# A change to a kernel

A Trainium2 kernel in Tile for eight cores. Each change is traced through the code before it is run; then its result is given, and at the end why.

## The inputs

From the reference program:

~~~python
kernel_name = 'mk_decoder_preln_d1_seqx_r8_ea71b9'
~~~

The reference program's inputs, by name, type and shape, before any split over the cores:

~~~text
x: bfloat16 [16, 128, 256]
fside_S2_0: bfloat16 [128]
ctx_2048: bfloat16 [16, 128, 256]
L0_attn_Wq: bfloat16 [256, 256]
L0_attn_bq: bfloat16 [256]
L0_attn_Wk: bfloat16 [256, 256]
L0_attn_bk: bfloat16 [256]
L0_attn_Wv: bfloat16 [256, 256]
L0_attn_bv: bfloat16 [256]
L0_attn_Wo: bfloat16 [256, 256]
L0_attn_bo: bfloat16 [256]
L0_xattn_k: bfloat16 [16, 256]
L0_ffn_gate_w: bfloat16 [16, 256]
L0_ffn_expert_gate_up: bfloat16 [16, 352, 256]
L0_ffn_expert_down: bfloat16 [16, 256, 176]
L0_ffn_shared_gate_up: bfloat16 [1408, 256]
L0_ffn_shared_down: bfloat16 [256, 704]
L0_ffn_shared_gate_vec: bfloat16 [1, 256]
~~~

## The kernel

This version passes the check below.

~~~python
import contextlib
import numpy as np
import ml_dtypes
import concourse.bass as bass
import concourse.tile as tile
from concourse import mybir
BF = mybir.dt.bfloat16
F32 = mybir.dt.float32
ALU = mybir.AluOpType
ACT = mybir.ActivationFunctionType
AX = mybir.AxisListType
P = 128
NEG = -1.0e30
NCH = 28
def input_shard_spec():
    return {
        "x": (("core_a", "core_b", "hbm"), None, None),
        "ctx_2048": (("core_a", "core_b", "hbm"), None, None),
        "L0_ffn_expert_gate_up": (("core_a", "core_b", "hbm"), None, None),
        "L0_ffn_expert_down": (None, ("core_a", "core_b", "hbm"), None),
        "L0_ffn_shared_gate_up": (("core_a", "core_b", "hbm"), None),
        "L0_ffn_shared_down": (("core_a", "core_b", "hbm"), None),
    }
def _consts():
    bf = ml_dtypes.bfloat16
    d = {}
    e = np.arange(P)
    theta = 10000.0 ** (-(2.0 * ((e % 16) // 2)) / 16.0)
    ang = theta[:, None] * np.arange(P)[None, :]
    cos, sin = np.cos(ang), np.sin(ang)
    sgn = np.where(e % 2 == 0, -1.0, 1.0)[:, None]
    hm = (e[:, None] // 16 == np.arange(8)[None, :]) * 0.25
    d["rope"] = np.concatenate([cos, sgn * sin, hm], axis=1).astype(np.float32)
    ident = np.eye(P)
    mask = np.where(e[None, :] > e[:, None], NEG, 0.0)
    blk = (e[:, None] // 8 == e[None, :] // 8).astype(np.float32)
    row0 = np.zeros((P, P))
    row0[0] = 1.0
    es = np.zeros((P, P))
    es[e // 8, e] = 1.0
    d["bfc"] = np.concatenate([ident, mask, row0, blk, ident[::-1], es], axis=1).astype(bf)
    return d
def kernel(tc: tile.TileContext, ins: dict, outs: list) -> None:
    nc = tc.nc
    V, S, G, T = nc.vector, nc.scalar, nc.gpsimd, nc.tensor
    SP = nc.sync
    out = outs[0]
    C = _consts()
    cd = {k: nc.inline_tensor(v, name="cst_" + k) for k, v in C.items()}
    with contextlib.ExitStack() as st:
        cp = st.enter_context(tc.sbuf_pool(name="const", bufs=1))
        wk = st.enter_context(tc.sbuf_pool(name="work", bufs=2))
        def ct(shape, dt, name):
            return cp.tile(shape, dt, name=name)
        bW = ct([P, 6, 256], BF, "bW")
        V.memset(bW[:, 0:2, :], 0.0)
        wz = ct([P, 512], BF, "wz")
        V.memset(wz[:], 0.0)
        warm = ct([P, 1], F32, "warm")
        V.memset(warm[:], 0.0)
        nhalf = ct([P, 1], F32, "nhalf")
        V.memset(nhalf[:], -0.5)
        S.activation(warm[:], warm[:], ACT.Exp)
        x_sb = ct([P, 2, 256], BF, "x_sb")
        Wqk = ct([P, 4, 2, 256], BF, "Wqk")
        bfc = ct([P, 768], BF, "bfc")
        Wvo = ct([P, 2, 2, 256], BF, "Wvo")
        rope = ct([P, 264], F32, "rope")
        gun = ct([88, 10, 256], BF, "gun")
        dnn = ct([32, 16 * 176 + 768], BF, "dnn")
        V.memset(dnn[:, 2816 + 704 :], 0.0)
        def wload(name):
            return ins["L0_attn_W" + name][:, :].rearrange("(k p) e -> p k e", p=P)
        SP.dma_start(out=x_sb[:, 0, :], in_=ins["x"][0, :, :])
        SP.dma_start(out=Wqk[:, 0], in_=wload("q"))
        SP.dma_start(out=bfc[:], in_=cd["bfc"][:, :])
        SP.dma_start(out=Wqk[:, 1], in_=wload("k"))
        SP.dma_start(out=rope[:], in_=cd["rope"][:, :])
        SP.dma_start(out=x_sb[:, 1, :], in_=ins["x"][1, :, :])
        SP.dma_start(out=gun[:, 2:10], in_=ins["L0_ffn_expert_gate_up"][:, :, :].rearrange("e (q p) h -> p (e q) h", p=88))
        SP.dma_start(out=gun[:, 0:2], in_=ins["L0_ffn_shared_gate_up"][:, :].rearrange("(q p) h -> p q h", p=88))
        SP.dma_start(out=dnn[:, 0:2816].rearrange("p (e i) -> p e i", e=16), in_=ins["L0_ffn_expert_down"][:, :, :].rearrange("e h i -> h e i"))
        SP.dma_start(out=dnn[:, 2816 : 2816 + 704], in_=ins["L0_ffn_shared_down"][:, :])
        SP.dma_start(out=Wvo[:, 0], in_=wload("v"))
        c_sb = ct([P, 2, 256], BF, "c_sb")
        SP.dma_start(out=c_sb[:], in_=ins["ctx_2048"][:, :, :].rearrange("b s e -> s b e"))
        SP.dma_start(out=Wvo[:, 1], in_=wload("o"))
        kpad = nc.dram_tensor("kpad", [16, 384], BF)
        kst = ct([16, 384], BF, "kst")
        toep = ct([P, 16, 256], BF, "toep")
        skip = ct([P, 1], BF, "skip")
        gwn = ct([P, 256], BF, "gwn")
        V.memset(kst[:, 256:384], 0.0)
        V.memset(gwn[:], 0.0)
        mygu = ct([P, 4 * 352], BF, "mygu")
        mysg = ct([P, 2 * 176], BF, "mysg")
        mywd = ct([P, NCH * 32], BF, "mywd")
        egT = ct([P, 4, 8, 352], BF, "egT")
        sgT = ct([P, 2, 1472], BF, "sgT")
        wdT = ct([P, 8, NCH, 32], BF, "wdT")
        V.memset(sgT[:, :, 1408:1472], 0.0)
        ident, maskn, row0, blk, flip = (bfc[:, i * P : (i + 1) * P] for i in range(5))
        esel = bfc[:, 640:768]
        hm = rope[:, 256:264]
        tabs = [rope[:, 0:P], rope[:, P : 2 * P]]
        mask4 = maskn.unsqueeze(1).broadcast_to([P, 4, P])
        ident4 = ident.unsqueeze(1).broadcast_to([P, 4, P])
        bd = ct([P, P], BF, "bd")
        mpad = [ct([P, P], BF, f"mpad{b}") for b in range(2)]
        cwpad = [ct([P, P], BF, f"cwpad{b}") for b in range(2)]
        vaug = [ct([P, 16, 17], BF, f"vaug{b}") for b in range(2)]
        for b in range(2):
            V.memset(mpad[b][:], 0.0)
            V.memset(cwpad[b][:], 0.0)
            V.memset(vaug[b][:], 1.0)
        cT = ct([P, 2, 2, P], BF, "cT")
        cTr = ct([P, 2, 2, P], BF, "cTr")
        cE = ct([P, 2, 2, 16, 8, 8], BF, "cE")
        gwT = ct([P, 2, 17], BF, "gwT")
        x1 = ct([P, 2, 256], F32, "x1")
        x2 = ct([P, 2, 256], F32, "x2")
        ob = [ct([P, 256], BF, f"ob{b}") for b in range(2)]
        every = [ct([P, 8, 256], BF, f"every{b}") for b in range(2)]
        kin = ct([16, 256], BF, "kin")
        ps = st.enter_context(tc.psum_pool(name="ps", bufs=1, reuse_waits="tile"))
        st.enter_context(tc.manual_schedule())
        def pst(shape, dt, tag):
            return ps.tile(shape, dt, name=tag, tag=tag, bufs={"s0": 3, "s1": 2, "pt": 2, "o": 1}[tag])
        def wt(shape, dt, tag, bufs=1):
            return wk.tile(shape, dt, name=tag, tag=tag, bufs=bufs)
        class Batch:
            def __init__(self, b):
                self.b = b
                self.s = f"s{b}"
            def wt(self, shape, dt, tag, bufs=1):
                return wt(shape, dt, f"{tag}_{self.b}", bufs)
            def ln_a(self, src, parts=(0, 1, 2)):
                if 0 in parts:
                    self.src = src
                    self.st6 = self.wt([P, 6], F32, "st6", 2)
                    V.bn_stats(self.st6[:], src)
                if 1 in parts:
                    self.mv = self.wt([P, 2], F32, "mv", 2)
                    V.bn_aggr(self.mv[:], self.st6[:])
                if 2 in parts:
                    ve = self.wt([P, 1], F32, "ve", 2)
                    V.tensor_scalar(ve[:], self.mv[:, 1:2], 1e-5, None, ALU.add)
                    self.rs = self.wt([P, 1], F32, "rs", 2)
                    G.tensor_tensor(self.rs[:], ve[:], nhalf[:], ALU.pow)
            def ln_b(self):
                self.xn = self.wt([P, 256], BF, "xn", 2)
                V.tensor_scalar(self.xn[:], self.src, self.mv[:, 0:1], self.rs[:, 0:1], ALU.subtract, ALU.mult)
            def flip2(self, src, copy=S.copy):
                tp = pst([P, 2, P], BF, "pt")
                for k in range(2):
                    T.transpose(tp[:, k, :], src[:, k * P : (k + 1) * P], ident)
                dst = self.wt([P, 2, P], BF, "tT", 2)
                copy(dst[:], tp[:])
                return dst
            def xnT(self, copy=S.copy):
                self.xT = self.flip2(self.xn, copy)
            def proj(self, rot, fs=(0, 1)):
                if fs[0] == 0:
                    self.pd = pst([P, 4, P], F32, self.s)
                dst = self.pd
                for f in fs:
                    for c in range(2):
                        cs = slice(c * P, (c + 1) * P)
                        o = dst[:, f * 2 + c, :]
                        for k in range(2):
                            T.matmul(o, lhsT=Wqk[:, rot * 2 + f, k, cs], rhs=self.xT[:, k, :], start=(k == 0), stop=False)
                        T.matmul(o, lhsT=bW[:, rot * 2 + f, cs], rhs=row0, start=False, stop=True)
                if rot:
                    self.pr = dst
                else:
                    self.pq = dst
            def projv(self):
                self.pv = pst([P, 256], F32, "pt")
                for k in range(2):
                    T.matmul(self.pv[:], lhsT=self.xT[:, k, :], rhs=Wvo[:, 0, k, :], start=(k == 0), stop=False)
                T.matmul(self.pv[:], lhsT=row0, rhs=bW[:, 4, :], start=False, stop=True)
            def rope1(self):
                self.t1 = self.wt([P, 4, P], BF, "t1")
                V.tensor_tensor(self.t1[:], self.pq[:], tabs[0].unsqueeze(1).broadcast_to([P, 4, P]), ALU.mult)
            def rope2(self, part):
                if part == 0:
                    self.t2 = self.wt([P, 4, P], BF, "t2")
                    V.tensor_tensor(self.t2[:], self.pr[:], tabs[1].unsqueeze(1).broadcast_to([P, 4, P]), ALU.mult)
                else:
                    self.qk = self.wt([P, 2, 2, P], BF, "qk")
                    V.tensor_tensor(
                        self.qk[:].rearrange("p f c s -> p (f c s)"),
                        self.t1[:].rearrange("p f s -> p (f s)"),
                        self.t2[:].rearrange("p f s -> p (f s)"),
                        ALU.add,
                    )
                    self.qbd = self.wt([P, 2, 8, P], BF, "qbd")
            def vcopy(self):
                S.copy(vaug[self.b][:, :, 0:16], self.pv[:].rearrange("p (h d) -> p h d", h=16))
            def heads(self, on_act, on_pool=(), which=range(8)):
                for h in which:
                    if h in on_act:
                        S.activation(self.qbd[:, :, h, :], self.qk[:, 0, :, :], ACT.Copy, scale=hm[:, h : h + 1])
                    else:
                        (G if h in on_pool else V).tensor_scalar(self.qbd[:, :, h, :], self.qk[:, 0, :, :], hm[:, h : h + 1], None, ALU.mult)
            def score(self, g, parts=(0, 1)):
                self.sas = getattr(self, "sas", {})
                if 0 in parts:
                    self.sas[g] = pst([P, 4, P], F32, self.s)
                    T.matmul(self.sas[g][:], lhsT=ident, rhs=mask4, start=True, stop=False)
                if 1 in parts:
                    for j in range(4):
                        h = g * 4 + j
                        T.matmul(self.sas[g][:, j, :], lhsT=self.qbd[:, h // 8, h % 8, :], rhs=self.qk[:, 1, h // 8, :], start=False, stop=(j == 3))
            def rowmax(self, g):
                V.tensor_reduce(mpad[self.b][:, g * 4 : g * 4 + 4], self.sas[g][:], AX.X, ALU.max, negate=True)
            def maxT(self):
                mps = pst([P, P], BF, "pt")
                T.transpose(mps[:], mpad[self.b][:], ident)
                self.mT = self.wt([P, P], BF, "mT")
                S.copy(self.mT[:], mps[:])
            def scoreT(self, g, parts=(0, 1)):
                self.sbs = getattr(self, "sbs", {})
                if 0 in parts:
                    self.sbs[g] = sb = pst([P, 4, P], F32, self.s if g < 2 else "s0")
                    c = g // 2
                    T.matmul(sb[:], lhsT=self.qk[:, 1, c, :], rhs=self.qbd[:, c, (g % 2) * 4 : (g % 2) * 4 + 4, :], start=True, stop=False)
                    if g == 3:
                        T.matmul(sb[:], lhsT=maskn, rhs=ident4, start=False, stop=False)
                if 1 in parts:
                    for j in range(4):
                        h = g * 4 + j
                        T.matmul(self.sbs[g][:, j, :], lhsT=ident[:, h : h + 1].broadcast_to([P, P]), rhs=self.mT[:], start=False, stop=(j == 3))
            def expo(self, g):
                ee = self.wt([P, 4, P], BF, "ee", 4)
                S.activation(ee[:], self.sbs[g][:], ACT.Exp)
                self.lastee = ee
                if g != 3:
                    em = self.wt([P, 4, P], BF, "em", 4)
                    G.affine_select(em[:], ee[:], [[0, 4], [1, P]], ALU.is_ge, 0.0, base=0, channel_multiplier=-1)
                    ee = em
                self.sbs[g] = ee
            def av(self, g):
                if g == 0:
                    self.o = pst([P, 16, 17], F32, "o")
                for j in range(4):
                    h = g * 4 + j
                    T.matmul(self.o[:, h, :], lhsT=self.sbs[g][:, j, :], rhs=vaug[self.b][:, h, :], start=True, stop=True)
            def norm(self):
                r = self.wt([P, 16, 1], F32, "r")
                V.reciprocal(r[:], self.o[:, :, 16:17])
                self.on = self.wt([P, 256], BF, "on")
                V.tensor_tensor(self.on[:].rearrange("p (h d) -> p h d", h=16), self.o[:, :, 0:16], r[:].broadcast_to([P, 16, 16]), ALU.mult)
            def onT(self, copy=S.copy):
                self.oT = self.flip2(self.on, copy)
            def wo(self):
                self.y = pst([P, 256], F32, "pt")
                for k in range(2):
                    T.matmul(self.y[:], lhsT=self.oT[:, k, :], rhs=Wvo[:, 1, k, :], start=(k == 0), stop=False)
                T.matmul(self.y[:], lhsT=row0, rhs=bW[:, 5, :], start=False, stop=True)
            def addx(self):
                V.tensor_tensor(x1[:, self.b, :], self.y[:], x_sb[:, self.b, :], ALU.add)
            def skipcv(self):
                self.cv = self.wt([P, 256], BF, "cv")
                G.tensor_tensor(self.cv[:], self.xn[:], c_sb[:, self.b, :], ALU.mult)
            def skipmm(self):
                self.hk = pst([P, 256], F32, "pt")
                T.matmul(self.hk[:], lhsT=bd[:], rhs=self.cv[:], start=True, stop=True)
            def skipadd(self):
                self.sk = self.wt([P, 256], F32, "sk")
                hs = self.wt([P, 256], F32, "hs")
                S.copy(hs[:], self.hk[:])
                G.tensor_tensor(self.sk[:], hs[:], c_sb[:, self.b, :], ALU.mult)
                G.tensor_tensor(self.sk[:], self.sk[:], x1[:, self.b, :], ALU.add)
            def kvmul(self, l, hh, eng=V):
                if l == hh == 0:
                    self.kv = self.wt([P, 2, 16, 8, 8], BF, "kv")
                    self.z = self.wt([P, 2, 16, 8, 8], BF, "z")
                    self.vT = self.xT[:].rearrange("p l (h i) -> p l h i", h=16)
                hs = slice(hh * 8, hh * 8 + 8)
                eng.tensor_tensor(self.kv[:, l, hs], self.vT[:, l, hs].unsqueeze(2).broadcast_to([P, 8, 8, 8]), cE[:, self.b, l, hs], ALU.mult)
            def conv(self, l, hh):
                yp = pst([P, 8, 8, 8], F32, self.s)
                kv = self.kv
                for h8 in range(8):
                    h = hh * 8 + h8
                    if l == 0:
                        T.matmul(yp[:, h8], lhsT=toep[:, h, P:256], rhs=kv[:, 0, h], start=True, stop=True)
                    else:
                        T.matmul(yp[:, h8], lhsT=toep[:, h, 0:P], rhs=kv[:, 0, h], start=True, stop=False)
                        T.matmul(yp[:, h8], lhsT=toep[:, h, P:256], rhs=kv[:, 1, h], start=False, stop=True)
                self.yps = getattr(self, "yps", {})
                self.yps[l, hh] = yp
            def evac(self, l, hh):
                ysb = self.wt([P, 8, 8, 8], BF, "ysb", 2)
                S.copy(ysb[:], self.yps[l, hh][:])
                self.yps[l, hh] = ysb
            def gate(self, l, hh):
                hs = slice(hh * 8, hh * 8 + 8)
                cTv = cTr[:, self.b, l, :].rearrange("p (h i) -> p h i", h=16)
                V.tensor_tensor(self.z[:, l, hs], self.yps[l, hh][:], cTv[:, hs].unsqueeze(2).broadcast_to([P, 8, 8, 8]), ALU.mult)
            def back(self, l):
                if l == 0:
                    self.hy = pst([P, 256], F32, self.s)
                for i in range(8):
                    T.matmul(
                        self.hy[:, l * P : (l + 1) * P],
                        lhsT=self.z[:, l, :, :, i].rearrange("p h j -> p (h j)"),
                        rhs=flip,
                        start=(i == 0),
                        stop=(i == 7),
                    )
            def addh(self):
                V.tensor_tensor(x2[:, self.b, :], self.sk[:], self.hy[:], ALU.add)
            def logits(self):
                rp = pst([P, 17], F32, "pt")
                for k in range(2):
                    T.matmul(rp[:], lhsT=self.xT[:, k, :], rhs=gwT[:, k, :], start=(k == 0), stop=(k == 1))
                self.rp = rp
            def top4(self):
                rp = self.rp
                m8 = self.wt([P, 8], F32, "m8")
                V.max(m8[:], rp[:, 0:16])
                nm = self.wt([P, 1], F32, "nm")
                V.tensor_scalar(nm[:], m8[:, 0:1], -0.5, None, ALU.mult)
                self.th = th = self.wt([P, 17], F32, "th")
                S.activation(th[:, 0:16], rp[:, 0:16], ACT.Tanh, bias=nm[:, 0:1], scale=0.5)
                S.activation(th[:, 16:17], rp[:, 16:17], ACT.Tanh, scale=0.5)
                self.m8 = m8
            def top(self):
                self.tk = self.wt([P, 16], F32, "top")
                V.tensor_scalar(self.tk[:], self.rp[:, 0:16], self.m8[:, 3:4], None, ALU.is_ge)
            def weigh(self, step):
                th = self.th
                if step == 0:
                    self.den = self.wt([P, 16], F32, "den")
                    V.tensor_scalar(self.den[:], th[:, 0:16], -1.0, 1.0, ALU.mult, ALU.add)
                elif step == 1:
                    V.reciprocal(self.den[:], self.den[:])
                elif step == 2:
                    V.tensor_tensor(self.den[:], self.den[:], self.tk[:], ALU.mult)
                elif step == 3:
                    self.ex = self.wt([P, 16], F32, "ex")
                    self.ssum = self.wt([P, 1], F32, "ssum")
                    V.scalar_tensor_tensor(self.ex[:], th[:, 0:16], 1.0, self.den[:], ALU.add, ALU.mult, accum_out=self.ssum[:])
                    self.sg = self.wt([P, 1], F32, "sg")
                    V.tensor_scalar(self.sg[:], th[:, 16:17], 0.5, 0.5, ALU.mult, ALU.add)
                elif step == 4:
                    V.reciprocal(self.ssum[:], self.ssum[:])
                else:
                    V.tensor_scalar(cwpad[self.b][:, 0:16], self.ex[:], self.ssum[:, 0:1], None, ALU.mult)
            def cwt(self):
                cps = pst([P, P], BF, "s1" if self.b else "pt")
                T.transpose(cps[:], cwpad[self.b][:], ident)
                self.cwT = self.wt([P, P], BF, "cwT")
                V.tensor_copy(self.cwT[:], cps[:])
            def cwb(self):
                cwps = pst([P, P], F32, "pt")
                T.matmul(cwps[:], lhsT=esel, rhs=self.cwT[:], start=True, stop=True)
                self.cwB = self.wt([P, P], BF, "cwB")
                V.tensor_copy(self.cwB[:], cwps[:])
            def gateup(self, it, halves=False):
                gu = pst([P, 2, 2, P], F32, "s1" if (it % 5 in (1, 3) if self.b else it in (3, 4)) else "s0")
                for g, j in ((0, 0), (1, 0), (0, 1), (1, 1)):
                    ch = it * 2 + j
                    for k in range(2):
                        if ch < 6:
                            w = sgT[:, k, g * 704 + ch * P : g * 704 + (ch + 1) * P]
                        else:
                            w = egf[:, k * 2 + g, bass.ds(ch - 6, P, step=22)]
                        T.matmul(gu[:, g, j, :], lhsT=w, rhs=self.xT[:, k, :], start=(k == 0), stop=(k == 1))
                s_ = self.wt([P, 2, P], BF, "s_", 6)
                for js in (slice(0, 1), slice(1, 2)) if halves else (slice(0, 2),):
                    S.activation(s_[:, js], gu[:, 0, js], ACT.Silu)
                self.gus = getattr(self, "gus", {})
                self.gus[it] = (s_, gu)
            def act(self, it, halves=False):
                s_, gu = self.gus[it]
                a_ = self.wt([P, 2, P], BF, "a_", 8)
                for js in (slice(0, 1), slice(1, 2)) if halves else (slice(0, 2),):
                    V.tensor_tensor(a_[:, js], s_[:, js], gu[:, 1, js], ALU.mult)
                self.gus[it] = a_
            def cwmul(self, it, eng=V):
                if it >= 3:
                    h_ = self.wt([P, 2, P], BF, "h_", 6)
                    eng.tensor_tensor(h_[:], self.gus[it][:], self.cwB[:].unsqueeze(1).broadcast_to([P, 2, P]), ALU.mult)
                    self.gus[it] = h_
            def down(self, it):
                if not hasattr(self, "acc"):
                    self.acc = pst([P, 2, 256], F32, "o")
                    self.accs = self.acc[:, 0, :] if self.b == 0 else pst([P, 256], F32, "pt")[:]
                for j in range(2):
                    ch = it * 2 + j
                    T.matmul(self.acc[:, 1, :] if it >= 3 else self.accs, lhsT=self.gus[it][:, j, :], rhs=wdT[:, :, ch, :], start=ch in (0, 6), stop=ch in (5, NCH - 1))
            def partial(self):
                self.fx = self.wt([P, 256], F32, "fx")
                if self.b == 0:
                    S.activation(self.fx[:], self.accs, ACT.Copy, scale=self.sg[:, 0:1])
                    G.tensor_tensor(self.fx[:], self.fx[:], x2[:, self.b, :], ALU.add)
                else:
                    V.tensor_tensor(self.fx[:], self.acc[:, 1, :], x2[:, self.b, :], ALU.add)
            def final(self):
                if self.b == 0:
                    V.tensor_tensor(ob[self.b][:], self.acc[:, 1, :], self.fx[:], ALU.add)
                else:
                    V.scalar_tensor_tensor(ob[self.b][:], self.accs, self.sg[:, 0:1], self.fx[:], ALU.mult, ALU.add)
            def send(self):
                b = self.b
                parts = (slice(0, P),) if b == 0 else (slice(0, 48), slice(48, 88), slice(88, P))
                with tc.collective(replica_groups=[list(range(8))], shared_outs=[every[b][:]], sems=len(parts)) as cc_:
                    for ps_, recv in zip(parts, cc_.sems):
                        cc_.remote_dma_broadcast_einops(every[b][ps_], ob[b][ps_], remote_sem=recv, repeat="R p f -> S p R f")
                    for ps_, recv in zip(parts, cc_.sems):
                        cc_.wait_inc(recv, 16, acquire=[every[b][ps_]])
                for ps_ in parts:
                    SP.dma_start(out=out[:, :, :].rearrange("(r b) s e -> b s r e", b=2)[b, ps_], in_=every[b][ps_])
        egf = egT[:].rearrange("p kg r x -> p kg (r x)")
        wtiles = {}
        def weights_pe():
            wp = pst([P, 8, P], BF, "s0")
            wq = pst([P, 8, P], BF, "s0")
            wtiles["gu"] = [t[:].rearrange("p a b -> p (a b)") for t in (wp, wq)]
            for k in range(2):
                for g in range(2):
                    for e in range(2):
                        for q in range(2):
                            n = g * 4 + e * 2 + q
                            T.transpose(wtiles["gu"][k][:, n * 88 : n * 88 + 88], gun[:, 2 + e * 4 + g * 2 + q, k * P : (k + 1) * P], ident[0:88, 0:88])
            wtiles["sg"] = ws = pst([P, 2, 2, 88], BF, "pt")
            for k in range(2):
                for q in range(2):
                    T.transpose(ws[:, k, q, :], gun[:, q, k * P : (k + 1) * P], ident[0:88, 0:88])
        def weights_pe2(cs):
            if cs[0] == 0:
                wtiles["wd"] = pst([P, NCH, 32], BF, "s0")
            wd = wtiles["wd"]
            for c in cs:
                src = dnn[:, 2816 + c * P : 2816 + (c + 1) * P] if c < 6 else dnn[:, bass.ds(c - 6, P, step=22)]
                T.transpose(wd[:, c, :], src, ident[0:32, 0:32])
        def weights_copy(which):
            if which < 2:
                S.copy(mygu[:, which * 704 : (which + 1) * 704], wtiles["gu"][which][:, 0:704])
            else:
                S.copy(mysg[:], wtiles["sg"][:].rearrange("p k q r -> p (k q r)"))
        def weights_copy2():
            S.copy(mywd[:], wtiles["wd"][:].rearrange("p c h -> p (c h)"))
        sending = tc.collective(replica_groups=[list(range(8))], shared_outs=[egT[:], sgT[:], wdT[:]], sems=3)
        def weights_send(which):
            if which == 0:
                wtiles["cc"] = sending.__enter__()
            cc_ = wtiles["cc"]
            a, b, c = cc_.sems
            if which == 0:
                cc_.remote_dma_broadcast_einops(
                    sgT[:, :, 0:1408].rearrange("p k (r x) -> p k r x", r=8), mysg[:].rearrange("p (k x) -> p k x", k=2), remote_sem=a, repeat="R p k x -> S p k R x"
                )
            elif which == 1:
                cc_.remote_dma_broadcast_einops(egT[:], mygu[:].rearrange("p (g x) -> p g x", g=4), remote_sem=b, repeat="R p g x -> S p g R x")
            else:
                cc_.remote_dma_broadcast_einops(wdT[:].rearrange("p r c h -> p r (c h)"), mywd[:], remote_sem=c, repeat="R p x -> S p R x")
                cc_.wait_inc(a, 16, acquire=[sgT[:]])
                cc_.wait_inc(b, 16, acquire=[egT[:]])
                cc_.wait_inc(c, 16, acquire=[wdT[:]])
                sending.__exit__(None, None, None)
        def swap_w(f):
            w0, w1 = (Wqk[:, f2].rearrange("p k (i two) -> p k i two", two=2) for f2 in (f, f + 2))
            for t_ in range(2):
                V.tensor_copy(w1[:, :, :, t_], w0[:, :, :, 1 - t_])
        def swap_b():
            bv = bW[0:1].rearrange("p f (i two) -> p f i two", two=2)
            for t_ in range(2):
                S.copy(bv[:, 2:4, :, t_], bv[:, 0:2, :, 1 - t_])
        def toeplitz():
            G.tensor_copy(kst[:, 0:256], kin[:, ::-1])
            SP.dma_start(out=kpad[:, :], in_=kst[:])
            SP.dma_start(out=skip[:], in_=ins["fside_S2_0"][:].unsqueeze(1))
            SP.dma_start(out=gwn[0:16, :], in_=ins["L0_ffn_gate_w"][:, :])
            SP.dma_start(out=gwn[16:17, :], in_=ins["L0_ffn_shared_gate_vec"][:, :])
            SP.dma_start(out=toep[:], in_=bass.AP(tensor=kpad[:, :].tensor, offset=0, ap=[[1, P], [384, 16], [1, 256]]))
        cts = {}
        def ctx1(b):
            cts[b] = tp = pst([P, 2, P], BF, "s0" if b else "pt")
            for k in range(2):
                T.transpose(tp[:, k, :], c_sb[:, b, k * P : (k + 1) * P], ident)
            S.copy(cT[:, b, :, :], tp[:])
        PE, COPY = 0, 1
        def ctx2(b, part):
            if part == PE:
                cts[b] = tr = pst([P, 2, P], F32, "pt")
                T.matmul(tr[:], lhsT=flip, rhs=cT[:, b, :, :], start=True, stop=True)
            else:
                S.copy(cTr[:, b, :, :], cts[b][:])
        def ctx3(b, l):
            cTv = cT[:, b, :, :].rearrange("p l (h j) -> p l h j", h=16)
            G.tensor_copy(cE[:, b, l, :, :, :], cTv[:, l, :, :].unsqueeze(3).broadcast_to([P, 16, 8, 8]))
        def rest(part):
            if part == PE:
                cts["gw"] = tp = pst([P, 2, P], BF, "s0")
                for k in range(2):
                    T.transpose(tp[:, k, :], gwn[:, k * P : (k + 1) * P], ident)
            else:
                V.tensor_scalar(bd[:], blk, skip[:, 0:1], None, ALU.mult)
                S.copy(gwT[:], cts["gw"][:, :, 0:17])
        A, B = Batch(0), Batch(1)
        def filler(n):
            fps = pst([P, 512], F32, "s0")
            for _ in range(n):
                T.matmul(fps[:], lhsT=wz[:, 0:P], rhs=wz[:], start=True, stop=True)
        filler(8)
        for f, name in ((0, "q"), (1, "k")):
            G.dma_start(out=bW[0:1, f, :], in_=ins["L0_attn_b" + name][:].unsqueeze(0))
        V.memset(bW[:, 4:6, :], 0.0)
        V.memset(bW[:, 2:4, :], 0.0)
        A.ln_a(x_sb[:, 0, :])
        G.dma_start(out=kin[:], in_=ins["L0_xattn_k"][:, :])
        swap_w(0)
        A.ln_b()
        A.xnT()
        swap_b()
        B.ln_a(x_sb[:, 1, :])
        swap_w(1)
        for f, name in ((4, "v"), (5, "o")):
            G.dma_start(out=bW[0:1, f, :], in_=ins["L0_attn_b" + name][:].unsqueeze(0))
        B.ln_b()
        A.proj(0)
        A.proj(1)
        B.xnT()
        A.rope1()
        A.rope2(0)
        A.rope2(1)
        toeplitz()
        B.proj(0)
        A.heads((1, 4, 6), (7,))
        A.score(0, (0,))
        A.score(2, (0,))
        A.score(1, (0,))
        A.score(0, (1,))
        A.score(2, (1,))
        A.rowmax(0)
        B.proj(1)
        A.score(1, (1,))
        A.rowmax(2)
        A.score(3)
        A.rowmax(1)
        A.projv()
        A.vcopy()
        A.scoreT(0, (0,))
        A.rowmax(3)
        A.scoreT(1, (0,))
        A.maxT()
        A.scoreT(2, (0,))
        A.scoreT(0, (1,))
        A.expo(0)
        B.rope1()
        A.scoreT(1, (1,))
        A.expo(1)
        B.rope2(0)
        A.scoreT(2, (1,))
        A.expo(2)
        B.rope2(1)
        A.scoreT(3)
        A.expo(3)
        B.heads(())
        weights_pe()
        ctx1(0)
        for g in range(4):
            A.av(g)
        weights_copy(2)
        weights_send(0)
        weights_copy(0)
        ctx3(0, 0)
        ctx2(0, PE)
        B.score(0)
        A.norm()
        B.rowmax(0)
        A.onT()
        weights_copy(1)
        weights_send(1)
        B.score(1)
        weights_pe2(range(0, 8))
        ctx2(0, COPY)
        B.rowmax(1)
        ctx3(0, 1)
        A.wo()
        ctx1(1)
        ctx2(1, PE)
        ctx2(1, COPY)
        B.score(2)
        A.addx()
        A.ln_a(x1[:, 0, :])
        weights_pe2(range(8, 28))
        weights_copy2()
        B.score(3)
        rest(PE)
        B.rowmax(2)
        A.ln_b()
        rest(COPY)
        A.xnT()
        filler(2)
        B.rowmax(3)
        A.skipcv()
        A.skipmm()
        B.maxT()
        weights_send(2)
        A.kvmul(0, 0)
        A.kvmul(0, 1)
        A.conv(0, 0)
        A.kvmul(1, 0)
        A.conv(0, 1)
        A.skipadd()
        A.evac(0, 1)
        A.kvmul(1, 1)
        A.conv(1, 0)
        A.gate(0, 0)
        A.evac(1, 0)
        A.conv(1, 1)
        B.scoreT(0)
        B.expo(0)
        A.gate(0, 1)
        A.gate(1, 0)
        B.scoreT(1)
        B.expo(1)
        A.back(0)
        A.gate(1, 1)
        A.back(1)
        A.addh()
        A.ln_a(x2[:, 0, :])
        B.scoreT(2)
        B.expo(2)
        B.scoreT(3)
        B.projv()
        B.expo(3)
        B.vcopy()
        S.activation(warm[:], B.lastee[:, 3, 0:1], ACT.Silu)
        ctx3(1, 0)
        filler(3)
        A.ln_b()
        A.xnT(V.tensor_copy)
        for g in range(4):
            B.av(g)
        filler(1)
        B.norm()
        ctx3(1, 1)
        A.logits()
        A.gateup(0)
        B.onT()
        A.top4()
        A.gateup(1)
        B.wo()
        A.gateup(2)
        A.act(0)
        A.top()
        A.weigh(0)
        A.weigh(1)
        A.act(1)
        B.addx()
        B.ln_a(x1[:, 1, :], (0,))
        A.gateup(3)
        A.weigh(2)
        B.ln_a(None, (1,))
        A.down(0)
        A.weigh(3)
        B.ln_a(None, (2,))
        A.gateup(4)
        A.weigh(4)
        A.act(2)
        A.weigh(5)
        A.gateup(5)
        A.down(1)
        B.ln_b()
        A.cwt()
        A.gateup(6)
        B.xnT()
        A.act(3)
        A.act(4)
        A.act(5)
        A.cwb()
        A.gateup(7)
        B.kvmul(0, 0)
        B.kvmul(1, 1, G)
        B.skipcv()
        A.act(6)
        B.kvmul(0, 1)
        A.cwmul(3)
        B.kvmul(1, 0)
        pe = {
            6: [lambda: B.conv(0, 0), lambda: B.conv(0, 1)],
            7: [lambda: B.conv(1, 0), B.skipmm, lambda: B.conv(1, 1)],
            8: [lambda: B.back(0)],
            12: [B.xnT],
        }
        dve = {
            6: [lambda: B.evac(0, 0), lambda: B.evac(0, 1)],
            7: [lambda: B.gate(0, 0), lambda: B.evac(1, 0), lambda: B.gate(0, 1), B.skipadd, lambda: B.evac(1, 1)],
            8: [lambda: B.gate(1, 0), lambda: B.gate(1, 1), lambda: B.back(1)],
            10: [B.addh, lambda: B.ln_a(x2[:, 1, :])],
            11: [B.ln_b],
        }
        for it in range(6, 14):
            if it > 7:
                A.act(it - 1)
            if it < 12:
                A.gateup(it + 2)
            A.down(it - 4)
            for f in pe.get(it, ()):
                f()
            A.cwmul(it - 2, G if it in (7, 9, 11, 13) else V)
            if it == 8:
                A.partial()
            for f in dve.get(it, ()):
                f()
        A.down(10)
        B.logits()
        B.top4()
        A.act(13)
        A.cwmul(12)
        B.gateup(0)
        B.top()
        B.weigh(0)
        A.down(11)
        B.gateup(1)
        B.weigh(1)
        A.cwmul(13)
        B.weigh(2)
        A.down(12)
        B.gateup(3)
        B.act(0)
        B.weigh(3)
        A.down(13)
        B.gateup(4)
        B.weigh(4)
        B.act(1)
        A.final()
        A.send()
        B.weigh(5)
        B.act(3)
        B.down(0)
        B.gateup(5)
        B.act(4)
        B.cwt()
        B.down(1)
        B.cwb()
        B.cwmul(3)
        B.cwmul(4)
        order = [3, 4, 5, 6, 7, 8, 9, 10, 11, 12, 13, 2]
        for n in range(3, 12):
            it = order[n]
            B.gateup(it, it == 2)
            if n > 3:
                B.down(order[n - 4])
            B.act(order[n - 1])
            B.cwmul(order[n - 1])
        B.down(11)
        B.down(12)
        B.act(2, True)
        B.down(13)
        B.partial()
        B.down(2)
        B.final()
        B.send()
~~~

## The check

Each version is built for the chip and then run in the instruction-level simulator with its race detector on. The run must end, and the outputs must be finite and agree with the reference within bounds. A version can fail by a data race, a semaphore race, a deadlock, NaN or inf, wrong values, a read of memory that it has not written, or a refusal by the build. The simulator fills memory that was never written with NaN and refuses most reads of bytes that still belong to an earlier tile. Tile gives a tile its slot at its first write; tiles of one tag take their slots in the order in which the code first writes them, while other ready work may be reordered; a deadlock over slots is found when the kernel is built.

## Change 1, to the kernel above

~~~diff
--- before.py
+++ after.py
@@ -426,6 +426,7 @@
                         for q in range(2):
                             n = g * 4 + e * 2 + q
                             T.transpose(wtiles["gu"][k][:, n * 88 : n * 88 + 88], gun[:, 2 + e * 4 + g * 2 + q, k * P : (k + 1) * P], ident[0:88, 0:88])
+        def weights_pe1():
             wtiles["sg"] = ws = pst([P, 2, 2, 88], BF, "pt")
             for k in range(2):
                 for q in range(2):
@@ -441,9 +442,9 @@
             if which < 2:
                 S.copy(mygu[:, which * 704 : (which + 1) * 704], wtiles["gu"][which][:, 0:704])
             else:
-                S.copy(mysg[:], wtiles["sg"][:].rearrange("p k q r -> p (k q r)"))
-        def weights_copy2():
-            S.copy(mywd[:], wtiles["wd"][:].rearrange("p c h -> p (c h)"))
+                V.tensor_copy(mysg[:], wtiles["sg"][:].rearrange("p k q r -> p (k q r)"))
+        def weights_copy2(c0, c1):
+            S.copy(mywd[:, c0 * 32 : c1 * 32], wtiles["wd"][:, c0:c1].rearrange("p c h -> p (c h)"))
         sending = tc.collective(replica_groups=[list(range(8))], shared_outs=[egT[:], sgT[:], wdT[:]], sems=3)
         def weights_send(which):
             if which == 0:
@@ -548,6 +549,7 @@
         A.rowmax(3)
         A.scoreT(1, (0,))
         A.maxT()
+        weights_pe1()
         A.scoreT(2, (0,))
         A.scoreT(0, (1,))
         A.expo(0)
@@ -560,71 +562,71 @@
         B.rope2(1)
         A.scoreT(3)
         A.expo(3)
+        weights_copy(2)
+        weights_send(0)
         B.heads(())
         weights_pe()
+        weights_copy(0)
+        weights_copy(1)
         ctx1(0)
         for g in range(4):
             A.av(g)
-        weights_copy(2)
-        weights_send(0)
-        weights_copy(0)
-        ctx3(0, 0)
-        ctx2(0, PE)
+        weights_send(1)
         B.score(0)
         A.norm()
         B.rowmax(0)
         A.onT()
-        weights_copy(1)
-        weights_send(1)
+        ctx3(0, 0)
+        ctx3(0, 1)
         B.score(1)
-        weights_pe2(range(0, 8))
+        A.wo()
+        A.addx()
+        A.ln_a(x1[:, 0, :])
+        ctx2(0, PE)
         ctx2(0, COPY)
         B.rowmax(1)
-        ctx3(0, 1)
-        A.wo()
         ctx1(1)
+        weights_pe2(range(0, 14))
+        weights_copy2(0, 14)
         ctx2(1, PE)
         ctx2(1, COPY)
+        weights_pe2(range(14, 28))
         B.score(2)
-        A.addx()
-        A.ln_a(x1[:, 0, :])
-        weights_pe2(range(8, 28))
-        weights_copy2()
+        weights_copy2(14, 28)
+        A.ln_b()
+        A.xnT()
+        B.rowmax(2)
+        A.skipcv()
         B.score(3)
+        A.skipmm()
         rest(PE)
-        B.rowmax(2)
-        A.ln_b()
         rest(COPY)
-        A.xnT()
-        filler(2)
-        B.rowmax(3)
-        A.skipcv()
-        A.skipmm()
-        B.maxT()
-        weights_send(2)
         A.kvmul(0, 0)
+        A.kvmul(1, 1, G)
         A.kvmul(0, 1)
         A.conv(0, 0)
         A.kvmul(1, 0)
         A.conv(0, 1)
+        weights_send(2)
         A.skipadd()
         A.evac(0, 1)
-        A.kvmul(1, 1)
+        A.gate(0, 0)
         A.conv(1, 0)
-        A.gate(0, 0)
+        B.rowmax(3)
         A.evac(1, 0)
+        A.gate(0, 1)
         A.conv(1, 1)
+        B.maxT()
+        A.gate(1, 0)
+        A.back(0)
+        A.gate(1, 1)
         B.scoreT(0)
         B.expo(0)
-        A.gate(0, 1)
-        A.gate(1, 0)
-        B.scoreT(1)
-        B.expo(1)
-        A.back(0)
-        A.gate(1, 1)
         A.back(1)
         A.addh()
         A.ln_a(x2[:, 0, :])
+        B.scoreT(1)
+        B.expo(1)
         B.scoreT(2)
         B.expo(2)
         B.scoreT(3)
~~~

### Trace

1. The hunks in order.
 - `weights_pe` is split: the `ws` transposes (tag `pt`) become `weights_pe1`, and `wp`/`wq` (tag `s0`) stay.
 - `weights_copy(2)` moves from `S.copy` to `V.tensor_copy`, from PSUM `ws` to SBUF `mysg`.
 - `weights_copy2(c0, c1)` copies a range of `wd` into the same range of `mywd`.
 - `weights_pe1()` is called after `A.maxT()`.
 - The large reorder: `weights_copy(2)` and `weights_send(0)` come before `B.heads`; both `mygu` copies come before `ctx1(0)`; `ctx3(0, *)` and `A.wo` move; `wd` is built in two halves (0–13, 14–27); `A.skipmm` moves relative to `rest`; `filler(2)` goes; `A.kvmul(1, 1, G)` moves to GpSimd; `weights_send(2)`, the gates, `B.rowmax(3)`, `B.maxT`, `back` and `scoreT` are permuted.

2. `weights_pe1` and its slot. Tag `pt` has 2 slots. Its sequence is A's `tp`, B's `tp`, `pv`, `mps`, `ws`. Does `ws` wait on something later? `pv` is read by `A.vcopy()`, which stands earlier, so a slot frees without help from later code. `gun[:, 0:2]` is filled by an earlier DMA and `ident` comes from `bfc`. The body writes `wtiles["sg"]` before `weights_copy(2)` looks it up. This place closes.

3. The new Vector copy. It has one PSUM input in bf16 and an SBUF bf16 output of 2*2*88 = 352 elements per partition, and `mysg` is 2*176 = 352 wide. The Trainium skill's PSUM page lets VectorE read PSUM at any element-aligned dtype. `weights_send(0)` follows it in code and reads `mysg` after that write. Legal, and the sizes agree.

4. `weights_pe`, then the copies. On `s0` (3 slots) the tiles before are A's `sbs[1]`, `sbs[2]`, `sbs[3]`. `wp` and `wq` need the slots of `sbs[1]` and `sbs[2]`, freed by `A.expo(1)` and `A.expo(2)`, both earlier. `weights_copy(0)` and `weights_copy(1)` write `mygu[0:704]` and `mygu[704:1408]`, and `weights_send(1)` follows both. Closed.

5. Tag `pt` afterwards: `ctx1(0)` takes the `mps` slot (read by the `S.copy` in `maxT`), `A.onT` that of `ws` (Vector copy earlier), `A.wo` that of `ctx1(0)` (its own `S.copy`), `ctx2(0, PE)` that of `onT`, and `ctx2(1, PE)` that of `y` (`A.addx` is now earlier). Each predecessor's reader precedes in code, so no cycle appears. `ctx3(0, 0)` and `ctx3(0, 1)` read `cT[:, 0]`, written by `ctx1(0)`.

6. The two halves of `wd`. `weights_pe2(range(0, 14))` has `cs[0] == 0`, so it allocates `wd` on `s0` after `ctx1(1)` has taken the slot of `sbs[3]`; `wd` takes that of `wp`, already copied. The second call has `cs[0] == 14` and reuses `wtiles["wd"]`. c = 0 reads `dnn[:, 2816:2944]`, c = 5 reads up to 2816+768 = 3584, the width of `dnn`; c = 6 starts at 0, and c = 27 starts at 21 and ends at 21+127*22 = 2815. The copies cover 0–447 and 448–895, and 28*32 = 896. All indices hold.

7. Does the second half collide with the Scalar read of the first? `weights_copy2(0, 14)` reads the bank that PE then writes with c = 14. The Trainium skill calls two engines on one bank and quadrant a `PSUM_COLLISION`. Both accesses belong to the one tile `wd`, and Tile serializes same-bank pairs of two engines within a tensor, so PE waits for the copy. The transposes clear bits, not data, and nothing accumulates here. This suspicion does not survive.

8. `A.skipmm` against `rest`. The method runs `T.matmul(self.hk[:], lhsT=bd[:], rhs=self.cv[:], start=True, stop=True)`. Who writes `bd`? It is created by `bd = ct([P, P], BF, "bd")`; the loop after it memsets only `mpad`, `cwpad` and `vaug`. The sole writer is `V.tensor_scalar(bd[:], blk, skip[:, 0:1], None, ALU.mult)` in the COPY branch of `rest`. Before the change the order was `rest(COPY)`, `A.xnT()`, `filler(2)`, `B.rowmax(3)`, `A.skipcv()`, `A.skipmm()`. The new order is `A.skipcv()`, `B.score(3)`, `A.skipmm()`, `rest(PE)`, `rest(COPY)`.

9. Could another call of `rest(COPY)` or some dependency restore the order? `rest(COPY)` is called once. Dependencies are traced in code order, so at the matmul `bd` has no earlier writer to wait on, and the later `tensor_scalar` becomes a write after a read: it must wait for the matmul rather than precede it. Nor can `bd` hold an earlier value: its pool has `bufs=1` and its tag is its own name, so no prior tile fills it. The matmul therefore reads all 128x128 elements of a tile without any write, and indeed before the first write that would give the tile its slot. This is not a race, because the wrong order is fixed by the program.

10. Convolution slots on `s0` after `ctx1(1)`, `wd`, `gw`: `conv(0,0)` takes the slot of `ctx1(1)`; `conv(0,1)` that of `wd` (second copy earlier); `conv(1,0)` that of `gw` (`rest(COPY)` earlier); `conv(1,1)` that of `conv(0,0)`, freed by `gate(0, 0)`, now earlier; `back(0)` that of `conv(0,1)`, freed by `evac(0, 1)`. B's `scoreT(2)` and `scoreT(3)` follow `evac(1, 0)` and `gate(1, 1)`. No cycle.

11. `A.kvmul(1, 1, G)` uses `self.kv`, made by `kvmul(0, 0)` one line above; its operands `vT` and `cE` are in SBUF, so GpSimd may take them. `back(0)` needs `z[:, 0]`, written by `gate(0, 0)` and `gate(0, 1)`, both earlier; `back(1)` follows `gate(1, 0)` and `gate(1, 1)`. On `s1`, `B.scoreT(0)` and `B.scoreT(1)` follow `B.rowmax(2)` and `B.rowmax(3)`, and `B.maxT` follows all four row maxima. `weights_send(2)` follows both halves of `mywd`.

12. Weighing. The one fault is `A.skipmm()` ahead of `rest(COPY)`, certain on every schedule. If the read were let through, the NaN fill would pass to `hk`, `sk` and `x2`, but the unwritten read comes first. The forecast is a failure by a read of memory never written, in `bd`.

Verdict before the run: it reads memory that it has not written, or goes out of bounds (chance of passing: 2 in 100).

### Result

The version read memory that it had not written, or went out of bounds.

~~~text
concourse.bass_interp.WorkerFailure: Worker process crashed during simulation: 1 (exit code 1), 2 (exit code 1), 3 (exit code 1), 4 (exit code 1), 5 (exit code 1), 6 (exit code 1), 7 (exit code 1), 8 (exit code 1)
Worker 1 raised RuntimeError: Attempt to read data for sbuf tensor bd_144 (id: 28) accessed memory that's uninitialized
(The other workers' errors are in this exception's `raised`, and on stderr.)
~~~

## Trying a fix

Steps 8 and 9 found this. The uninitialized `bd_144` is `bd`, the `lhsT` of `A.skipmm()`, traced before its sole writer in `rest(COPY)`. A repair must put that writer first; moving only `A.skipmm()` below `rest(COPY)` keeps the rest of the reorder.

~~~diff
--- before.py
+++ after.py
@@ -599,7 +599,7 @@
         A.skipcv()
         B.score(3)
-        A.skipmm()
         rest(PE)
         rest(COPY)
+        A.skipmm()
         A.kvmul(0, 0)
         A.kvmul(1, 1, G)
~~~

The matmul now has `V.tensor_scalar(bd[:], ...)` as an earlier writer and waits for it. `hk` uses tag `pt` and `gw` uses `s0`, so neither tag's order changes; the slot of `gw` is that of `wq`, freed by `weights_copy(1)`. `skip` and `gwn` are loaded earlier in `toeplitz()`. The remaining risk is a second fault in the large reorder that the crash hid, such as in the split `wd` copies; the slot chains show none. Chance of passing: 90 in 100.

The patched version passed the check.

The patched version passed, on the simulator and not on a chip. The run confirms that moving the one line suffices and that no other fault behind the crash fails this check. The patch cures the fault. The data needs only that the matmul follow the write of `bd` in `rest(COPY)`; the patch also places it behind the transposes of `rest(PE)` in PE's queue, as in the kernel before the change. It gives up issuing `A.skipmm()` ahead of `rest(PE)` and `rest(COPY)`. By the code, both `rest` calls could instead move above `A.skipcv()`.

## Why change 1 failed

The rule, that a tile must be written before it is read, comes from the check. Tile derives dependencies in code order, so a writer that stands later in the code can only be ordered behind the read.

Before the change, `rest(COPY)` stood before `A.skipcv()` and `A.skipmm()`, which protected the read.

A chip would be harmed too: by the code, PE would multiply by whatever SBUF held there, and batch A's skip term would be wrong (not run).

The trace in hindsight. Steps 8 and 9 decided it, and both hold. Step 9's claim that this is a fixed program order and not a race fits the kind of error reported.

Step 10's slot count holds by the code: with 3 slots on `s0` and the order `ctx1(1)`, `wd`, `gw`, `conv(0,0)` takes the slot of `ctx1(1)`.

A deadlock over slots is found when the kernel is built, and the failing version got past the build into the simulator, which agrees with steps 5 and 10 that no cycle appears. The patched version keeps the same tile sequence on `s0` and on `pt`, and it passed.

To carry over. When a reorder moves an instruction that reads a tile, or a call that fills it, find every writer of that tile and confirm that writes covering all that is read still stand earlier in the code than the read.
